# A change to a kernel

A Trainium2 kernel in raw Bass. Each change is traced through the code before it is run; then its result is given, and at the end why.

## The inputs

From the reference program:

~~~python
kernel_name = 'mk_perceiver_d1_seqx_r2_d00bf1'
~~~

The reference program's inputs, by name, type and shape:

~~~text
x: float32 [1, 512, 512]
ctx_1024: float32 [1, 8192, 512]
L0_xattn_Wq: float32 [512, 512]
L0_xattn_bq: float32 [512]
L0_xattn_Wk: float32 [512, 512]
L0_xattn_bk: float32 [512]
L0_xattn_Wv: float32 [512, 512]
L0_xattn_bv: float32 [512]
L0_xattn_Wo: float32 [512, 512]
L0_xattn_bo: float32 [512]
L0_attn_W_Q: float32 [512, 512]
L0_attn_W_K: float32 [512, 512]
L0_attn_W_V: float32 [512, 512]
L0_attn_W_O: float32 [512, 512]
L0_attn_q_ln_w: float32 [32]
L0_attn_q_ln_b: float32 [32]
L0_attn_k_ln_w: float32 [32]
L0_attn_k_ln_b: float32 [32]
L0_attn_sparse_W_V: float32 [16, 32, 128]
L0_attn_sparse_W_O: float32 [16, 128, 32]
L0_ffn_Wg: float32 [512, 8]
L0_ffn_W1: float32 [8, 512, 1024]
L0_ffn_b1: float32 [8, 1024]
L0_ffn_W2: float32 [8, 1024, 512]
L0_ffn_b2: float32 [8, 512]
~~~

## The kernel

This version passes the check below. Parts that the changes do not touch are left out, as marked.

~~~python
from contextlib import ExitStack
import concourse.bass as bass
from concourse import mybir
F32 = mybir.dt.float32
F32R = mybir.dt.float32r
BF16 = mybir.dt.bfloat16
U32 = mybir.dt.uint32
ALU = mybir.AluOpType
ACT = mybir.ActivationFunctionType
AX = mybir.AxisListType
P = 128
D = 512
DC = D // P
N = 512
NT = N // P
# ... lines 16 to 18 left out
KT = CH // P
H = 16
HD = D // H
HG = P // HD
G = H // HG
SCALE = HD ** -0.5
# ... lines 25 to 27 left out
E = 8
FF = 1024
FC = FF // P
NEG = -3.0e38
STK = 3 * HD
# ... lines 33 to 35 left out
RING = 3
BLOCKS = NCH // 2
PER_BLOCK = G * NT * 2
ITEMS = ([("k", 0), ("k", 1)]
# ... lines 40 to 47 left out
def allocators(nc, stack, tag):
    def sb(name, shape, dt=F32):
        return stack.enter_context(nc.sbuf_tensor(f"{tag}_{name}", shape, dt))
    def pb(name, shape, dt=F32):
        return stack.enter_context(nc.psum_tensor(f"{tag}_{name}", shape, dt))
    def sem(name):
        return stack.enter_context(nc.semaphore(f"{tag}_{name}"))
    return sb, pb, sem
# ... lines 56 to 60 left out
        mm = pe.matmul(out, left, right, start=(n == 0), stop=(n == 3 * len(a) - 1))
# ... lines 62 to 78 left out
def prepare(nc, c):
    c.spent = []
    with ExitStack() as stack:
        sb, pb, _ = allocators(nc, stack, "prep")
        def sem(name):
            c.spent.append(nc.alloc_semaphore(name=f"prep_{name}"))
# ... lines 85 to 91 left out
        hT = sb("hT", [P, DC, N])
        tp = [pb(f"tp{i}", [P, N]) for i in range(2)]
        qp = [pb(f"qp{i}", [P, N]) for i in range(2)]
        x_in, wq_in, wk_in, wv_in, small_in = (sem(n) for n in ("x_in", "wq_in", "wk_in", "wv_in", "small_in"))
        s_const, s_ident = sem("const"), sem("ident")
        s_stats, s_var, s_std, s_rstd, s_h = sem("stats"), sem("var"), sem("std"), sem("rstd"), sem("h")
        s_tp, s_hT, s_q, s_qT, s_qhi, s_qlo, s_whi, s_wlo = (
            sem(n) for n in ("tp", "hT", "q", "qT", "qhi", "qlo", "whi", "wlo"))
# ... lines 100 to 114 left out
        def _(pool):
            pool.memset(c.ident[:, :], 0.0).then_inc(s_ident, 1)
            pool.wait_ge(s_ident, 1)
            pool.affine_select(out=c.ident[:, :], in_=c.ident[:, :], compare_op=ALU.not_equal, fill=1.0,
# ... lines 119 to 126 left out
        def _(act):
# ... lines 128 to 131 left out
            for k in range(DC):
                act.wait_ge(s_tp, k + 1)
                act.activation(hT[:, k, :], tp[k % 2][:, :], ACT.Copy).then_inc(s_hT, 1)
            act.wait_ge(wk_in, 16)
            act.activation(c.wk_hi[:, :, :], w_raw["wk"][:, :, :], ACT.Copy).then_inc(s_whi, 1)
            act.wait_ge(small_in, 48)
            for g in range(G):
                act.wait_ge(s_q, g + 1)
                act.activation(h[:, g, :], qp[g % 2][:, :], ACT.Identity, bias=c.bq[:, g:g + 1]).then_inc(s_qT, 1)
                if g == 0:
                    act.wait_ge(wv_in, 16)
                    act.activation(c.wv_hi[:, :, :], w_raw["wv"][:, :, :], ACT.Copy).then_inc(s_whi, 1)
# ... lines 144 to 162 left out
        def _(pe):
            pe.wait_ge(s_ident, 2)
            pe.wait_ge(s_h, NT)
            for k in range(DC):
                if k >= 2:
                    pe.wait_ge(s_hT, k - 1)
                for t in range(NT):
                    mm = pe.transpose(tp[k % 2][:, t * P:(t + 1) * P], h[:, t, k * P:(k + 1) * P], c.ident[:, :])
# ... lines 171 to 188 left out
def layer_norm(dve, x, h, stats, mv, std, rstd, s_stats, s_var, s_std, s_rstd, s_h):
# ... lines 190 to 199 left out
    for t in range(NT):
        dve.tensor_scalar(h[:, t, :], x[:, t, :], mv[:, t, 0:1], rstd[:, t:t + 1],
                          ALU.subtract, ALU.mult).then_inc(s_h, 1)
def project_context(nc, c):
    STEPS = BLOCKS * PER_BLOCK
    FIRST = KT + 1
    WHOLE = 3 * DC
    WIDE, NARROW = WHOLE // 2, WHOLE // 3
    CUT = (WHOLE * (len(ITEMS) * KT - FIRST) - NARROW * (STEPS - 1)) // (WIDE - NARROW)
    ABS = 3
    kinds = [kind for kind, _ in ITEMS for _ in range(4)]
    def count(kind, o):
        return kinds[:o].count(kind)
    def begun(i):
        return WIDE * min(i, CUT) + NARROW * max(i - CUT, 0)
    def pieces(i):
        at, end = begun(i), min(begun(i + 1), WHOLE * (len(ITEMS) * KT - FIRST))
        while at < end:
            stop = min(end, at - at % WHOLE + WHOLE)
            yield FIRST + at // WHOLE, at % WHOLE, at % WHOLE + stop - at
            at = stop
    def finished(i):
        return [o for o, _, end in pieces(i - 1) if end == WHOLE] if i else []
    with ExitStack() as stack:
        sb, pb, _ = allocators(nc, stack, "ctx")
        used = []
        def sem(name):
            used.append(nc.alloc_semaphore(name=f"ctx_{name}"))
# ... lines 228 to 234 left out
        dif = pb("dif", [P, 2 * CH])
        tot = [pb(f"tot{i}", [P, 2 * CH]) for i in range(2)]
# ... lines 237 to 248 left out
        def _(sp):
# ... lines 250 to 252 left out
            def queries(half):
                for place_, part in ((0, f32(c.q_hi[:, :, :])), (1, f32(c.q_hi[:, :, :])), (2, c.q_lo)):
                    for j in range(HG):
                        heads = slice(H // 2 * half + j, H // 2 * half + H // 2, HG)
                        sp.dma_start(f32(c.stacks[HD * place_:HD * place_ + HD, heads, :]),
                                     part[HD * j:HD * j + HD, 2 * half:2 * half + 2, :]).then_inc(s_stack, 16)
            load(2)
            for o in range(4 * len(ITEMS)):
                kind, n = ITEMS[o // 4]
                at = o % 4
                if o % 4 == 2 and o // 4 + 3 < len(ITEMS):
                    load(o // 4 + 3)
                if at % 2 == 0 or n == 0 and kind == "k":
                    continue
                w, two = at // 2, slice(at - 1, at + 1)
                if kind == "k":
# ... lines 269 to 272 left out
                if at == 3 and o // 4 >= len(ITEMS) - RING and o // 4 < len(ITEMS) - 1:
# ... lines 274 to 295 left out
        def _(pe):
            def project(o, begin, end):
                kind, n = ITEMS[o // 4]
                b, at, out = o // 4 % RING, o % 4, proj[o % 2][:, :]
                if begin == 0:
                    if at == 0:
# ... lines 302 to 307 left out
                cols = slice(at * P, at * P + P)
                if kind == "k":
# ... lines 310 to 317 left out
            def scores(i, out, keys, done):
                m, g, t, half = place(i)
                for r in range(2):
                    rows = slice(HD * (2 * half + r), HD * (2 * half + r) + HD)
# ... lines 322 to 328 left out
            for i in range(STEPS):
                if i + 1 < STEPS:
# ... lines 331 to 339 left out
                if i + 1 < STEPS:
# ... lines 341 to 345 left out
        def _(act):
            def evacuate(o):
                kind, n = ITEMS[o // 4]
                at, bank = o % 4, proj[o % 2][:, :]
                act.wait_ge(s_out, o + 1)
                if kind == "k":
                    if n >= 2:
                        act.wait_ge(k_hi_out[n % 2][at // 2], 16 * (n // 2))
                        if n < 4:
                            act.wait_ge(s_pair0, 2 * at + 2)
                        else:
                            act.wait_ge(s_pair, 2 * (n // 2 - 1))
                    act.activation(k_hi[n % 2][:, at, :], bank, ACT.Identity, bias=c.bk[:, at:at + 1]).then_inc(k_hi_done, 1)
                else:
                    if n >= 1:
                        act.wait_ge(v_out[at // 2], 16 * n)
                    act.activation(v[:, :, at, :], bank.rearrange("p (g d) -> p g d", g=G), ACT.Copy).then_inc(v_done, 1)
            for o in range(4, FIRST):
                evacuate(o)
            for i in range(STEPS):
# ... lines 366 to 372 left out
        def _(dve):
            def low(o):
                kind, n = ITEMS[o // 4]
                at = o % 4
                if kind == "k":
                    if n >= 1:
                        dve.wait_ge(k_lo_out[at // 2], 16 * n)
                    dve.wait_ge(k_hi_done, count("k", o + 1))
                    dve.scalar_tensor_tensor(out=k_lo[:, at, :], in0=proj[o % 2][:, :], scalar=c.bk[:, at:at + 1],
                                             in1=f32(k_hi[n % 2][:, at, :]), op0=ALU.add, op1=ALU.subtract).then_inc(k_lo_done, 1)
                    if n == 1:
                        even, odd = f32(k_hi[0][:, at, :]), f32(k_hi[1][:, at, :])
                        dve.tensor_tensor(k_dif[0][:, at, :], even, odd, ALU.subtract).then_inc(s_pair0, 1)
                        dve.tensor_tensor(k_sum[0][:, at, :], even, odd, ALU.add).then_inc(s_pair0, 1)
            for o in range(4, FIRST):
                low(o)
            for i in range(STEPS):
# ... lines 390 to 392 left out
                for r in range(2):
                    at = (HG * g + 2 * half + r) * NT + t
                    dve.tensor_tensor_reduce(out=size[:, i % ABS, r * CH:(r + 1) * CH], in0=tot[i % 2][:, r * CH:(r + 1) * CH],
                                             in1=size[:, i % ABS, r * CH:(r + 1) * CH], scale=0.5, scalar=NEG,
                                             op0=ALU.add, op1=ALU.max, accum_out=best[:, at, m:m + 1]).then_inc(s_max, 1)
                for o in finished(i):
                    low(o)
            dve.wait_ge(s_max, 2 * STEPS)
            dve.tensor_reduce(c.neg[:, :, :].rearrange("p h t -> p (h t)"), best[:, :, :], AX.X, ALU.max).then_inc(s_best, 1)
            dve.wait_ge(s_best, 1)
def stack_copies(engine, stacks, part, place, s_copy):
    for j in range(HG):
        src, dst = part[HD * j:HD * j + HD, :, :], stacks[HD * place:HD * place + HD, j::HG, :]
        if engine.engine == mybir.EngineType.SP:
            engine.dma_start(f32(dst), src).then_inc(s_copy, 16)
        elif engine.engine == mybir.EngineType.Activation:
            engine.activation(dst, src, ACT.Copy).then_inc(s_copy, 1)
        else:
            engine.tensor_copy(dst, src).then_inc(s_copy, 1)
def attend_context(nc, c):
    CHUNKS = 3
    PER_G = NCH * KT
    TILES = G * PER_G
    SLOTS = 6
# ... lines 417 to 426 left out
    with ExitStack() as stack:
        sb, pb, sem = allocators(nc, stack, "att")
        kst = [sb(f"kst{b}", [STK + 2, HG, CH], F32R) for b in range(CHUNKS)]
        val = [sb(f"val{b}", [P, KT, P]) for b in range(CHUNKS)]
        pr = sb("pr", [P, SLOTS, HG, N])
        tot = [sb(f"tot{b}", [P, HG, N]) for b in range(2)]
        rs = sb("rs", [P, N])
        whole = sb("whole", [P, N])
        sc = [pb(f"sc{s}", [P, 2 * N]) for s in range(PAIRS)]
        o, den = pb("o", [P, N]), pb("den", [P, N])
# ... lines 437 to 440 left out
        s_rs, s_norm, s_out = sem("rs"), sem("norm"), sem("out")
# ... lines 442 to 447 left out
        xh = pr[:, (TILES - 2) % SLOTS - 2, :, :]
        banks = [sc[(2 * TILES - n) % PAIRS][:, half * N:(half + 1) * N] for n in (3, 2, 1) for half in range(2)]
        acc, tp = banks[0:NT], banks[NT:] + [o[:, :], den[:, :]]
        s_bo, bo_in = sem("bo"), sem("bo_in")
        s_mm, s_x, s_stats, s_rstd, s_var, s_std, s_h, s_tp, s_hT = (
            sem(n) for n in ("mm", "x", "stats", "rstd", "var", "std", "h", "tp", "hT"))
        block = stack.enter_context(nc.Block())
        s_shift, s_turned = sem("shift"), sem("turned")
        shift = c.yT[:, 0, :].rearrange("p (t w) -> p t w", w=P)
        stage, s_stage = c.yT[:, 1, :], sem("stage")
        parts = shift.rearrange("p t (j w) -> p j t w", w=HD)
        def turn(pe, out):
            for t in range(NT):
                mm = pe.transpose(out[:, t * P:(t + 1) * P], shift[:, t, :], c.ident[:, :])
            mm.then_inc(s_turned, 1)
        def take_row(engine, h, bank, done):
            j = h % HG
            src, dst = bank[HD * j:HD * j + 2, 0:N], c.stacks[MROW:MROW + 2, h, :]
            if engine.engine == mybir.EngineType.Activation:
                engine.activation(dst, src, ACT.Copy).then_inc(done, 1)
            else:
                engine.tensor_copy(dst, src).then_inc(done, 1)
        def weigh(engine, g):
            engine.tensor_tensor(c.aoT[:, g, :], whole[:, :], rs[:, :], ALU.mult).then_inc(s_norm, 1)
            engine.wait_ge(s_norm, g + 1)
            engine.tensor_scalar(c.aoT[:, g, :], c.aoT[:, g, :], c.bv[:, g:g + 1], None, ALU.add).then_inc(s_out, 1)
# ... lines 474 to 493 left out
        def _(sp):
            for m in range(G * NCH):
# ... lines 496 to 498 left out
                for row, part in ((0, 0), (1, 1), (2, 0)):
                    sp.dma_start(f32(kst[b][HD * row:HD * row + HD, :, :]),
                                 c.k_dram[chunk, g, part].rearrange("(j d) k -> d j k", j=HG)).then_inc(k_in[b], 16)
# ... lines 502 to 515 left out
        def _(pe):
# ... lines 517 to 521 left out
            def scores(pair):
                T, s = divmod(pair, 2)
                m, at = T // KT, T % KT * P
# ... lines 525 to 530 left out
                for r in range(2):
                    j = 2 * s + r
                    mm = pe.matmul(sc[pair % PAIRS][:, r * N:(r + 1) * N], kst[m % CHUNKS][:, j, at:at + P],
                                   c.stacks[0:STK + 2, HG * (T // PER_G) + j, :], start=True, stop=True)
                mm.then_inc(s_sc, 1)
            def weighted(T):
# ... lines 537 to 542 left out
                for j in range(HG):
                    at = slice(HD * j, HD * j + HD)
                    mm = pe.matmul(o[at, :], val[m % CHUNKS][:, T % KT, at], pr[:, T % SLOTS, j, :],
                                   start=first, stop=False, skip_group_check=True)
                mm.then_inc(s_pv, 1)
            def sums(b):
# ... lines 549 to 555 left out
                for j in range(HG):
                    mm = pe.matmul(den[HD * j:HD * j + HD, :], c.ones[:, :], tot[b % 2][:, j, :],
# ... lines 558 to 588 left out
            for t in range(NT):
                pe.wait_ge(s_h, t + 1)
                for k in range(DC):
                    mm = pe.transpose(tp[t][:, k * P:(k + 1) * P], xh[:, t, k * P:(k + 1) * P], c.ident[:, :])
                mm.then_inc(s_tp, 1)
        @block.scalar
        def _(act):
# ... lines 596 to 598 left out
            for T in range(TILES):
# ... lines 600 to 602 left out
                for s in range(2):
                    act.wait_ge(s_sc, 2 * T + s + 1)
                    act.activation(pr[:, T % SLOTS, 2 * s:2 * s + 2, :],
                                   sc[(2 * T + s) % PAIRS][:, :].rearrange("p (j q) -> p j q", j=2), ACT.Exp,
                                   scale=SCALE).then_inc(s_exp, 1)
            def turned_rows(t):
                act.wait_ge(s_tp, t + 1)
                act.activation(c.hT[:, :, t * P:(t + 1) * P], tp[t].rearrange("p (k q) -> p k q", k=DC),
                               ACT.Copy).then_inc(s_hT, 1)
# ... lines 612 to 619 left out
        def _(dve):
            def shifts(g):
                heads = slice(HG * g, HG * g + HG)
                dve.wait_ge(s_turned, g)
                dve.tensor_copy(parts[:, :, :, 0], f32(shift_hi[:, heads, :])).then_inc(s_shift, 1)
                dve.scalar_tensor_tensor(out=parts[:, :, :, 1], in0=c.neg[:, heads, :], scalar=-1.0, in1=f32(shift_hi[:, heads, :]),
                                         op0=ALU.mult, op1=ALU.subtract).then_inc(s_shift, 1)
            dve.memset(shift, 0.0).then_inc(s_shift, 1)
            dve.tensor_scalar(shift_hi[:, :, :], c.neg[:, :, :], -1.0, None, ALU.mult).then_inc(s_shift, 1)
# ... lines 629 to 633 left out
            def add(T):
# ... lines 635 to 639 left out
                if v == 1:
                    if b >= 2:
                        dve.wait_ge(s_sum, b - 1)
                    so_far = pr[:, (T - 1) % SLOTS, :, :]
# ... lines 644 to 646 left out
                dve.tensor_tensor(tot[b % 2][:, :, :], so_far, pr[:, T % SLOTS, :, :], ALU.add).then_inc(s_add, 1)
            def invert(g):
# ... lines 649 to 651 left out
                dve.reciprocal(rs[:, :], den[:, :]).then_inc(s_rs, 1)
# ... lines 653 to 683 left out
            def normalised(t):
# ... lines 685 to 687 left out
                dve.tensor_scalar(xh[:, t, :], c.x[:, t, :], mv[:, t, 0:1], rstd[:, t:t + 1],
                                  ALU.subtract, ALU.mult).then_inc(s_h, 1)
# ... lines 690 to 709 left out
def load_mixing(sp, c, s_mm):
    wv, wo = mixing_parts(c)
    for j in range(HG):
        sp.dma_start(wv[HD * j:HD * j + HD, :, :], c.dram["spVT"]).then_inc(c.mix_in, 16)
    sp.wait_ge(s_mm, NT)
    for i in range(2):
        part = c.dram["spOT"][:, HD // 2 * i:HD // 2 * i + HD // 2, :]
        for j in range(2 * HG):
            sp.dma_start(wo[i][H * j:H * j + H, :, :], part).then_inc(c.mix_in, 16)
# ... lines 719 to 722 left out
def load_affine(sp, c):
    for j in range(HG):
        sp.dma_start(c.aff[HD * j:HD * j + HD, :], c.dram["affine"]).then_inc(c.aff_in, 16)
def key_rows(engine, c, part, place, groups, done):
    for j in range(HG):
        src, dst = part[HD * j:HD * j + HD, groups, :], c.skst[HD * place:HD * place + HD, j::HG, :][:, groups, :]
        engine.dma_start(f32(dst), src).then_inc(done, 16)
def self_projections(nc, c):
    TILES = 2 * NT
    with ExitStack() as stack:
        sb, pb, sem = allocators(nc, stack, "sp")
# ... lines 734 to 742 left out
        raw = [pb(f"raw{n}", [P, D]) for n in range(TILES)]
        s_raw, s_total, s_mean, s_cen, s_sq, s_spread, s_var, s_std, s_rstd, s_nrm, s_tp, s_full, s_hi, s_lo, s_v, s_scaled = (
            sem(n) for n in ("raw", "total", "mean", "cen", "sq", "spread", "var", "std", "rstd", "nrm", "tp", "full", "hi",
# ... lines 746 to 749 left out
        def heads(ap):
            return ap.rearrange("p (h d) -> p h d", d=HD)
        def wide(ap):
            return ap.unsqueeze(2).broadcast_to([P, H, HD])
# ... lines 754 to 763 left out
        def _(pe):
# ... lines 765 to 769 left out
            def turn(n):
                pe.wait_ge(s_nrm, n + 1)
                for g in range(G):
                    mm = pe.transpose(raw[n][:, g * P:(g + 1) * P], cen[:, n % 3, g * P:(g + 1) * P], c.ident[:, :])
# ... lines 774 to 795 left out
        def _(dve):
            def spreads(n):
# ... lines 798 to 802 left out
                dve.tensor_scalar(std[:, n % 2, :], spread[:, n % 2, :], 1.0 / HD, EPS, ALU.mult, ALU.add).then_inc(s_var, 1)
            def centre(n):
# ... lines 805 to 807 left out
                dve.tensor_scalar(mean[:, n % 2, :], total[:, n, :], 1.0 / HD, None, ALU.mult).then_inc(s_mean, 1)
# ... lines 809 to 811 left out
                dve.tensor_tensor(heads(cen[:, n % 3, :]), heads(raw[n][:, :]), wide(mean[:, n % 2, :]),
                                  ALU.subtract).then_inc(s_cen, 1)
            def scale(n):
                dve.wait_ge(s_std, n + 1)
                dve.reciprocal(rstd[:, n % 2, :], std[:, n % 2, :]).then_inc(s_rstd, 1)
                dve.wait_ge(s_rstd, n + 1)
                dve.tensor_tensor(heads(cen[:, n % 3, :]), heads(cen[:, n % 3, :]), wide(rstd[:, n % 2, :]),
                                  ALU.mult).then_inc(s_nrm, 1)
            def low(n):
                kind, t = divmod(n, NT)
                at = slice(t * P, t * P + P)
                dve.wait_ge(s_hi, n + 1)
                dve.wait_ge(s_full, n + 1)
                dve.tensor_tensor(lo[kind][:, :, at], full[:, n % 2, :, :], f32(hi[kind][:, :, at]), ALU.subtract).then_inc(s_lo, 1)
            centre(0)
            for n in range(1, TILES):
                spreads(n - 1)
                centre(n)
                scale(n - 1)
                if n >= 3:
                    low(n - 3)
            spreads(TILES - 1)
            scale(TILES - 1)
            for n in range(TILES - 3, TILES):
                low(n)
            dve.wait_ge(s_lo, TILES)
        @block.scalar
        def _(act):
            def root(n):
                act.wait_ge(s_var, n + 1)
                act.activation(std[:, n % 2, :], std[:, n % 2, :], ACT.Sqrt).then_inc(s_std, 1)
            def square(n):
                if n >= 1:
                    act.wait_ge(s_spread, n)
                act.wait_ge(s_cen, n + 1)
                act.activation(sq[:, :], cen[:, n % 3, :], ACT.Square).then_inc(s_sq, 1)
            def affine(n):
                kind, t = divmod(n, NT)
                col = 2 * kind
                act.wait_ge(s_tp, n + 1)
                src = raw[n][:, :].rearrange("p (g q) -> p g q", g=G)
                act.activation(hi[kind][:, :, t * P:t * P + P], src, ACT.Identity,
                               scale=c.aff[:, col:col + 1], bias=c.aff[:, col + 1:col + 2]).then_inc(s_hi, 1)
                if n >= 2:
                    act.wait_ge(s_lo, n - 1)
                act.activation(full[:, n % 2, :, :], src, ACT.Identity,
                               scale=c.aff[:, col:col + 1], bias=c.aff[:, col + 1:col + 2]).then_inc(s_full, 1)
            act.wait_ge(c.aff_in, 16 * HG)
            act.activation(c.aff[:, 0:2], c.aff[:, 0:2], ACT.Copy, scale=SCALE).then_inc(s_scaled, 1)
            act.wait_ge(s_scaled, 1)
            for n in range(TILES):
                if n:
                    root(n - 1)
                square(n)
                if n >= 2:
                    affine(n - 2)
            root(TILES - 1)
            affine(TILES - 2)
            act.wait_ge(s_v, 1)
            act.activation(c.sval[:, 0, :], raw[0][:, :], ACT.Copy).then_inc(s_val, 1)
            affine(TILES - 1)
            act.wait_ge(s_hi, TILES)
            key_rows(act, c, f32(hi[1][:, :, :]), 2, slice(0, 1), c.s_copy[0])
            for t in range(1, NT):
                act.wait_ge(s_v, t + 1)
                act.activation(c.sval[:, t, :], raw[t][:, :], ACT.Copy).then_inc(s_val, 1)
            act.wait_ge(s_val, NT)
        @block.gpsimd
        def _(pool):
            pool.wait_ge(s_lo, TILES)
            key_rows(pool, c, f32(lo[1]), 1, slice(0, 1), c.s_copy[2])
# ... lines 883 to 890 stand in the diff
        pr = [c.swqT[:, :, :], c.swkT[:, :, :]]
        den = sb("den", [P, G, STEPS])
        inv = sb("inv", [P, G, STEPS])
        vm = sb("vm", [P, H])
# ... lines 895 to 907 stand in the diff
        block = stack.enter_context(nc.Block())
        SPOTS = HG * HG
        SHORT = N // H
        def place(i):
            g, r = divmod(i, STEPS)
            return g, r // HG, r % HG
        def spot(g, n):
# ... lines 915 to 928 stand in the diff
                key_rows(sp, c, part, at, slice(1, G), c.s_copy[1])
        @block.tensor
        def _(pe):
            def whole(i):
                g, t, j = place(i)
                if i >= FULL:
                    pe.wait_ge(s_exp, i - FULL + 1)
                if i == STEPS:
                    pe.wait_ge(c.s_copy[1], 16 * HG * 3)
                pe.matmul(full[i % FULL][:, :], c.stacks[0:STK, HG * g + j, t * P:(t + 1) * P], c.skst[0:STK, HG * g + j, :],
# ... lines 939 to 967 stand in the diff
            for i in range(FULL - 1):
                whole(i)
            for i in range(ALL):
# ... lines 971 to 982 stand in the diff
                act.wait_ge(s_tp, i + 1)
# ... lines 984 to 995 stand in the diff
                if i >= KEPT:
                    act.wait_ge(s_tp, i - KEPT + 1)
                act.activation(prob[:, i % KEPT, :], full[i % FULL][:, :], ACT.Exp, bias=c.neg[:, HG * g + j, t:t + 1],
# ... lines 999 to 1010 stand in the diff
        def _(pool):
            wv, wo = mixing_parts(c)
            pool.memset(c.mix_bv[:, :], 0.0).then_inc(s_bv, 1)
            pool.wait_ge(c.mix_in, 16 * 5 * HG)
            done = add_up(pool, om[:, 0:HD // 2], wo[0], room, s_om, 0)
            pool.wait_ge(s_om, done)
            done = add_up(pool, om[:, HD // 2:], wo[1], room, s_om, done)
            pool.wait_ge(s_om, done)
            done = add_up(pool, vm[:, :], wv, room, s_om, done)
            pool.wait_ge(s_om, done)
            pool.tensor_scalar(om[:, :], om[:, :], 1.0 / TOPM, None, ALU.mult).then_inc(s_om, 1)
            pool.wait_ge(s_om, done + 1)
            pool.wait_ge(s_bv, 1)
            for j in range(HG):
                rows_ = slice(HD * j, HD * j + HD)
                pool.tensor_scalar(c.mix_bv[rows_, H * j:H * j + H], vm[rows_, :], 1.0 / TOPM, None, ALU.mult).then_inc(s_bv, 1)
                pool.wait_ge(s_bv, 2 + j)
            bo = c.mix_bo
            for half in range(2):
                rows_ = slice(64 * half, 64 * half + 64)
                pool.tensor_copy(bo[rows_, :, :], om[rows_, :].unsqueeze(1).broadcast_to([64, HG, HD])).then_inc(s_bo, 1)
                pool.wait_ge(s_bo, 3 * half + 1)
                pool.affine_select(out=bo[rows_, :, :], in_=bo[rows_, :, :], compare_op=ALU.is_ge, fill=0.0, base=0,
                                   pattern=[[-H, HG], [0, HD]], channel_multiplier=1).then_inc(s_bo, 1)
                pool.wait_ge(s_bo, 3 * half + 2)
                pool.affine_select(out=bo[rows_, :, :], in_=bo[rows_, :, :], compare_op=ALU.is_ge, fill=0.0, base=H - 1,
                                   pattern=[[H, HG], [0, HD]], channel_multiplier=-1).then_inc(s_bo, 1)
# ... lines 1038 to 1050 stand in the diff
        def _(dve):
            def highest(i):
                g, t, j = place(i)
                dve.wait_ge(s_full, i + 1)
                dve.tensor_reduce(c.neg[:, HG * g + j, t:t + 1], full[i % FULL][:, :], AX.X, ALU.max, negate=True).then_inc(s_max, 1)
            def move(i):
                dve.wait_ge(s_tp, i + 1)
# ... lines 1058 to 1064 stand in the diff
                dve.wait_ge(s_inv, g + 1)
                if g >= 2:
                    dve.wait_ge(s_rs, g - 1)
                dve.tensor_copy(wide[:, g % 2, :].rearrange("p (n d) -> p n d", d=HD),
# ... lines 1069 to 1092 stand in the diff
    with ExitStack() as stack:
        sb, pb, sem = allocators(nc, stack, "mix")
        flat = c.hT
        blank = sb("blank", [P, D])
        z = sb("z", [P, 2, N])
        left = sb("left", [P, 2, N])
        best = sb("best", [P, 2, 8])
        zs = sb("zs", [P, 2, N])
        stats = sb("stats", [P, NT, 6])
        mv = sb("mv", [P, NT, 2])
        std = sb("std", [P, NT])
        rstd = sb("rstd", [P, NT])
        zp = [pb(f"zp{i}", [P, N]) for i in range(2)]
        yp = [pb(f"yp{i}", [P, N]) for i in range(2)]
        acc = pb("acc", [P, NT, D])
        tp = [bank[:, :].rearrange("p (k q) -> p k q", k=DC) for bank in (*zp, *yp)]
        s_zp, s_z, s_zs, s_y, s_yT, s_round, s_blank, s_wiped = (
            sem(n) for n in ("zp", "z", "zs", "y", "yT", "round", "blank", "wiped"))
        s_mm, s_stats, s_var, s_std, s_rstd, s_x, s_h, s_tp, s_hT = (
            sem(n) for n in ("mm", "stats", "var", "std", "rstd", "x", "h", "tp", "hT"))
        iota = sb("iota", [P, E])
        edges = sb("edges", [P, 3, E])
        shifted = sb("shifted", [P, E])
        below = sb("below", [P, E, 3, E])
        earlier = sb("earlier", [P, P])
        every = sb("every", [P, P])
        big = sb("big", [P, NT])
        ex = sb("ex", [P, NT, E])
        su = sb("su", [P, NT])
        ri = sb("ri", [P, NT])
        prob = sb("prob", [P, NT, E])
        top = sb("top", [P, NT, 8])
        idx = sb("idx", [P, NT, 8], U32)
        idf = sb("idf", [P, NT, 8])
        pick = sb("pick", [P, 2, NT, E])
        mask = sb("mask", [P, NT, E])
        score = sb("score", [P, NT, E])
        two = sb("two", [P, NT])
        rt = sb("rt", [P, NT])
        more = sb("more", [P, 3, E])
        extra = sb("extra", [P, E])
        reach = sb("reach", [P, E, 3, E])
        ahead = sb("ahead", [P, E])
        move = sb("move", [P, E])
        late = sb("late", [P, NT, E])
        place = sb("place", [P, NT, E])
        spots = sb("spots", [P, 2, NT, E])
        mine = sb("mine", [P, NT, E])
        lg = acc[:, :, 0:E]
        rank = zp[0][:, 0:(NT + 1) * E].rearrange("p (t e) -> p t e", t=NT + 1)
        count = rank[:, NT, :]
        turned = yp[0]
        s_lg, s_step, s_exp, s_set, s_mask, s_rank, s_score, s_turned, s_scT = (
            sem(n) for n in ("lg", "step", "exp", "set", "mask", "rank", "score", "turned", "scT"))
        s_sub, s_slot = sem("sub"), sem("slot")
        block = stack.enter_context(nc.Block())
        @block.sync
        def _(sp):
            sp.dma_start(c.wg[:, :, :], c.dram["Wg"].rearrange("(k p) e -> p k e", p=P)).then_inc(c.gate_in, 16)
            sp.dma_start(c.b2[:, :], c.dram["b2"]).then_inc(c.gate_in, 16)
            sp.dma_start(c.b1[:, :, :], c.dram["b1"]).then_inc(c.gate_in, 16)
            for e in range(AHEAD):
                sp.dma_start(c.w1[e][:, :, :], c.dram["W1"][e].rearrange("(k p) f -> p k f", p=P)).then_inc(c.in1[e], 16)
                if e < 2:
                    sp.dma_start(c.w2[e][:, :, :], c.dram["W2"][e].rearrange("(k p) d -> p k d", p=P)).then_inc(c.in2[e], 16)
            sp.wait_ge(s_blank, 1)
            sp.dma_start(c.rows_dram.rearrange("(n p) d -> p n d", p=P),
                         blank[:, :].unsqueeze(1).broadcast_to([P, E + SPILL, D])).then_inc(s_wiped, 16)
# ... lines 1161 to 1165 left out
        def _(pe):
# ... lines 1167 to 1169 left out
            for t in range(NT):
                pe.matmul(acc[:, t, :], c.ident[:, :], c.x[:, t, :], start=True, stop=False, skip_group_check=True)
# ... lines 1172 to 1188 left out
            def turn(t):
                pe.wait_ge(s_h, t + 1)
                for k in range(DC):
                    mm = pe.transpose(tp[t][:, k, :], c.h[:, t, k * P:(k + 1) * P], c.ident[:, :])
# ... lines 1193 to 1213 left out
            for t in range(NT):
                mm = pe.transpose(turned[0:E, t * P:(t + 1) * P], score[:, t, :], c.ident[:, :])
            mm.then_inc(s_turned, 1)
        @block.scalar
        def _(act):
            for i in range(2):
                act.wait_ge(s_zp, 2 * i + 2)
                act.activation(z[:, i, :], zp[i][:, :], ACT.Copy).then_inc(s_z, 1)
            for b in range(G):
                act.wait_ge(s_y, b + 1)
                act.activation(c.yT[:, b, :], yp[b % 2][:, :], ACT.Copy).then_inc(s_yT, 1)
            def turned_rows(t):
                act.wait_ge(s_tp, t + 1)
                act.activation(c.hT[:, :, t * P:(t + 1) * P], tp[t], ACT.Copy).then_inc(s_hT, 1)
            for t in range(NT):
                act.wait_ge(s_stats, 2 * t + 1)
                act.activation(c.x[:, t, :], acc[:, t, :], ACT.Copy).then_inc(s_x, 1)
# ... lines 1231 to 1238 left out
            act.activation(c.scT[:, :], turned[0:E, :], ACT.Copy).then_inc(s_scT, 1)
            act.wait_ge(s_scT, 1)
        @block.vector
        def _(dve):
# ... lines 1243 to 1262 left out
            def keep(i):
                dve.wait_ge(s_round, struck[i])
                dve.scalar_tensor_tensor(out=zs[:, i, :], in0=left[:, i, :], scalar=NEG, in1=z[:, i, :],
                                         op0=ALU.is_equal, op1=ALU.mult).then_inc(s_zs, 1)
# ... lines 1267 to 1288 left out
            def normalised(t):
# ... lines 1290 to 1293 left out
                dve.tensor_scalar(c.h[:, t, :], c.x[:, t, :], mv[:, t, 0:1], rstd[:, t:t + 1],
                                  ALU.subtract, ALU.mult).then_inc(s_h, 1)
# ... lines 1296 to 1308 left out
            def wide(ap):
# ... lines 1310 to 1318 left out
            dve.tensor_tensor(ex[:, :, :], lg[:, :, :], wide(big[:, :]), ALU.subtract).then_inc(s_sub, 1)
# ... lines 1320 to 1322 left out
            step(dve.tensor_tensor(prob[:, :, :], ex[:, :, :], wide(ri[:, :]), ALU.mult))
            tops = [go(dve.max(out=top[:, t, :], in_=prob[:, t, :])) for t in range(NT)]
            for t in range(NT):
                dve.wait_ge(s_step, tops[t])
                indexed = go(dve.max_index(out=idx[:, t, :], in_max=top[:, t, :], in_values=prob[:, t, :]))
# ... lines 1328 to 1338 left out
            go(dve.tensor_tensor(c.share[:, :, :], pairs(top), rt[:, :].unsqueeze(1).broadcast_to([P, 2, NT]), ALU.mult))
            dve.wait_ge(s_mask, 1)
            step(dve.tensor_tensor(mine[:, :, :], prob[:, :, :], mask[:, :, :], ALU.mult))
            dve.tensor_tensor(score[:, :, :], mine[:, :, :], wide(rt[:, :]), ALU.mult).then_inc(s_score, 1)
            dve.wait_ge(s_rank, 1)
            step(dve.tensor_tensor(more[:, :, :], count.unsqueeze(1).broadcast_to([P, 3, E]), edges[:, :, :], ALU.is_gt))
            reached = go(dve.tensor_tensor(reach[:, :, :, :], more[:, :, :].unsqueeze(1).broadcast_to([P, E, 3, E]),
                                           below[:, :, :, :], ALU.mult))
# ... lines 1347 to 1349 left out
            placed = go(dve.scalar_tensor_tensor(out=place[:, :, :], in0=tall(iota[:, :]), scalar=128.0, in1=rank[:, 0:NT, :],
                                                 op0=ALU.mult, op1=ALU.add))
            dve.wait_ge(s_step, led)
            moved = go(dve.scalar_tensor_tensor(out=move[:, :], in0=ahead[:, :], scalar=128.0, in1=shifted[:, :],
                                                op0=ALU.mult, op1=ALU.add))
# ... lines 1355 to 1357 left out
            step(dve.scalar_tensor_tensor(out=late[:, :, :], in0=rank[:, 0:NT, :], scalar=128.0, in1=tall(move[:, :]),
                                          op0=ALU.is_ge, op1=ALU.mult))
            dve.wait_ge(s_step, placed)
            step(dve.tensor_tensor(place[:, :, :], place[:, :, :], late[:, :, :], ALU.add))
            step(dve.tensor_tensor(spots[:, :, :, :], pick[:, :, :, :], both(place[:, :, :]), ALU.mult))
# ... lines 1363 to 1386 left out
def experts(nc, c):
    TILES = E + SPILL
    KEPT = TILES - 2
    with ExitStack() as stack:
        sb, pb, sem = allocators(nc, stack, "ex")
# ... lines 1392 to 1403 left out
        hp = [pb(f"hp{i}", [P, FC, P]) for i in range(2)]
        yp = [pb(f"yp{i}", [P, D]) for i in range(2)]
        tx = pb("tx", [P, DC, P])
        spare = pb("spare", [P, D])
# ... lines 1408 to 1411 left out
        own, *part = [c.aoT[:, n, :].rearrange("p (t q) -> p t q", q=P) for n in range(3)]
# ... lines 1413 to 1417 left out
        s_own, s_bias, s_plus, s_step, s_part, s_turn, s_back, s_last, s_full = (
            sem(n) for n in ("own", "bias", "plus", "step", "part", "turn", "back", "last", "full"))
# ... lines 1420 to 1459 left out
        def _(pool):
# ... lines 1461 to 1464 left out
            for b in range(2):
                pool.wait_ge(y_out[b], 16 * ((KEPT + 1 - b) // 2))
# ... lines 1467 to 1476 left out
        def _(pe):
            def turn_rows(tau):
# ... lines 1479 to 1481 left out
                for k in range(DC):
                    mm = pe.transpose(tx[:, k, :], xin[tau % XIN][:, k * P:(k + 1) * P], c.ident[:, :])
# ... lines 1484 to 1496 left out
            def turn_shares(n):
# ... lines 1498 to 1501 left out
                for t in range(NT):
                    mm = pe.transpose(tx[:, t, :], part[n][:, t, :], c.ident[:, :])
                mm.then_inc(s_turn, 1)
            def join(n):
                tau = KEPT + n
# ... lines 1507 to 1559 left out
        def _(act):
            for tau in range(TILES):
# ... lines 1562 to 1569 left out
                for f in range(FC):
                    half, at = divmod(f, FC // 2)
                    if at == 0:
                        act.wait_ge(s_hp, 2 * tau + half + 1)
                    act.activation(hid[tau % 2][:, f, :], hp[tau % 2][:, f, :], ACT.Relu, bias=b1[:, f, :]).then_inc(s_hid, 1)
                if tau + 1 < TILES:
# ... lines 1576 to 1578 left out
                    for q in range(4):
                        fs = slice(QUARTER * q, QUARTER * q + QUARTER)
                        act.activation(w2_hi[:, fs, :], w2[tau % 2][:, fs, :], ACT.Copy).then_inc(s_hid, 1)
        @block.vector
        def _(dve):
# ... lines 1584 to 1612 left out
            def shares(n):
                step(dve.tensor_scalar(off[:, :, :], c.where[:, :, :], float(P * (KEPT + n)), None, ALU.subtract))
                for t in range(NT):
                    step(dve.tensor_scalar(part[n][:, t, :], c.number[:, :], off[:, 0, t:t + 1], c.share[:, 0, t:t + 1],
                                           ALU.is_equal, ALU.mult))
                    step(dve.tensor_scalar(own[:, t, :], c.number[:, :], off[:, 1, t:t + 1], c.share[:, 1, t:t + 1],
                                           ALU.is_equal, ALU.mult))
                    step(dve.tensor_tensor(part[n][:, t, :], part[n][:, t, :], own[:, t, :], ALU.add))
                dve.sem_inc(s_part, 1)
# ... lines 1622 to 1647 left out
            for tau in range(TILES):
# ... lines 1649 to 1660 left out
                if tau in (2, 3):
                    shares(tau - 2)
            for t in range(NT):
                dve.wait_ge(g_in[t], 32)
                for k in range(2):
# ... lines 1666 to 1669 left out
                    dve.scalar_tensor_tensor(out=c.x[:, t, :], in0=gy[:, 2 * t + k, :], scalar=c.share[:, k, t:t + 1],
                                             in1=c.x[:, t, :], op0=ALU.mult, op1=ALU.add).then_inc(s_x, 1)
# ... lines 1672 to 1676 left out
def perceiver_layer(nc, dram):
# ... lines 1678 to 1683 left out
    with ExitStack() as whole:
        sb, pb, sem = allocators(nc, whole, "g")
        c.ident = sb("ident", [P, P])
        c.ones = sb("ones", [P, HD])
        c.x = sb("x", [P, NT, D])
        c.hT = sb("hT", [P, DC, N])
        c.bq, c.bk, c.bv = sb("bq", [P, DC]), sb("bk", [P, DC]), sb("bv", [P, DC])
        c.neg = sb("neg", [P, H, NT])
        c.stacks = sb("stacks", [P, H, N], F32R)
        with ExitStack() as first:
            sb, pb, sem = allocators(nc, first, "f")
            c.q_hi, c.q_lo = sb("q_hi", [P, G, N], F32R), c.hT
# ... lines 1696 to 1703 left out
            c.proj = [pb(f"proj{i}", [P, CH]) for i in range(2)]
# ... lines 1705 to 1711 left out
        with ExitStack() as own:
            sb, pb, sem = allocators(nc, own, "o")
            c.swoT = sb("swoT", [P, DC, D])
            c.aoT = sb("aoT", [P, G, N])
            c.yT = sb("yT", [P, G, N])
            c.mix_bv, c.mix_bo = sb("mix_bv", [P, HG * H]), sb("mix_bo", [P, HG, HD])
# ... lines 1718 to 1720 left out
            with ExitStack() as attention:
                sb, pb, sem = allocators(nc, attention, "a")
# ... lines 1723 to 1726 left out
                c.skst = sb("skst", [STK + 2, H, N], F32R)
                c.sval = sb("sval", [P, NT, D])
                c.own_hi = [sb(f"own_hi{n}", [P, G, N], F32R) for n in range(2)]
                c.own_pr = sb("own_pr", [P, 2, HG, N])
# ... lines 1731 to 1734 left out
            with ExitStack() as ffn:
                sb, pb, sem = allocators(nc, ffn, "m")
# ... lines 1737 to 1749 left out
                c.share = sb("share", [P, 2, NT])
                c.where = sb("where", [P, 2, NT])
                c.number = sb("number", [P, P])
                c.scT = sb("scT", [E, N])
# ... lines 1754 to 1756 left out
def kernel(**inputs):
# ... lines 1758 to 1780 left out
    dram = {n: nc.dram_tensor(f"in_{n}", v.shape, _mybir.dt.from_np(v.dtype), kind="ExternalInput").ap()
            for n, v in arrays.items()}
    dram["out"] = nc.dram_tensor("out_0", (N, D), F32, kind="ExternalOutput").ap()
    perceiver_layer(nc, dram)
    r = _run(nc, [{f"in_{n}": v for n, v in arrays.items()}], core_ids=[0])
    return r.results[0]["out_0"].reshape(1, N, D)
~~~

## The check

Each version is built for the chip and then run in the instruction-level simulator with its race detector on. The run must end, and the outputs must be finite and agree with the reference within bounds. A version can fail by a data race, a semaphore race, a deadlock, NaN or inf, wrong values, a read of memory that it has not written, or a refusal by the build. The simulator fills memory that was never written with NaN and refuses most reads of bytes that still belong to an earlier tile.

## Change 1, to the kernel above

~~~diff
--- before.py
+++ after.py
@@ -883,8 +883,10 @@
 def self_attend(nc, c):
     STEPS = HG * NT
     ALL = G * STEPS
-    FULL = 3
+    FULL = 4
     KEPT = 3
+    BANKS = 3
+    LATE = 2
     with ExitStack() as stack:
         sb, pb, sem = allocators(nc, stack, "sa")
         prob = sb("prob", [P, KEPT, N])
@@ -895,13 +897,12 @@
         om = sb("om", [P, HD])
         held = sb("held", [P, 2, N])
         wide = sb("wide", [P, 2, N])
-        share = sb("share", [P, N])
+        share = sb("share", [P, 2, N])
         room = sb("room", [P, 2, N])[:, :, :].rearrange("p n (h m) -> p (n h) m", m=TOPM // 2)
         flat = c.hT
         full = [pb(f"full{n}", [P, N]) for n in range(FULL)]
-        tp = [pb(f"tp{n}", [P, N]) for n in range(2)]
-        o = [pb(f"o{n}", [P, N]) for n in range(2)]
-        rs = pb("rs", [P, N])
+        tp = [pb(f"tp{n}", [P, N]) for n in range(BANKS)]
+        o = pb("o", [P, N])
         s_full, s_max, s_exp, s_tp, s_even, s_odd, s_pv, s_inv, s_rs, s_wide, s_share, s_take = (
             sem(n) for n in ("full", "max", "exp", "tp", "even", "odd", "pv", "inv", "rs", "wide", "share", "take"))
         s_om, s_bv, s_bo, s_place, s_late, s_moved = (sem(n) for n in ("om", "bv", "bo", "place", "late", "moved"))
@@ -915,14 +916,31 @@
             j, i = divmod(n, HG)
             rows_in, rows_out = slice(HD * j, HD * j + HD), slice(HD * i, HD * i + HD)
             out = flat[rows_out, :, :].rearrange("d b (t g j) -> d b t g j", g=G, j=HG)[:, :, :, g, j]
-            return out, held[rows_in, g % 2, :].rearrange("d (b i t) -> d b i t", i=HG, t=SHORT)[:, :, i, :]
+            parts = [ap[rows_in, g % 2, :].rearrange("d (b i t) -> d b i t", i=HG, t=SHORT)[:, :, i, :] for ap in (held, share)]
+            return out, *parts
         def by_vector(i):
-            return i % HG == HG - 1
+            return i % HG == 1
         def moved_out(engine, i):
             if by_vector(i):
                 engine.wait_ge(s_odd, i // HG + 1)
             else:
-                engine.wait_ge(s_even, (HG - 1) * (i // HG) + i % HG + 1)
+                engine.wait_ge(s_even, (HG - 1) * (i // HG) + (1, 1, 2, 3)[i % HG])
+        turned = []
+        for i in range(ALL):
+            turned.append(("head", i))
+            if i % STEPS == LATE and i > STEPS:
+                turned.append(("share", i // STEPS - 1))
+        turned.append(("share", G - 1))
+        def bank(kind, n):
+            return tp[turned.index((kind, n)) % BANKS]
+        def bank_free(engine, kind, n):
+            at = turned.index((kind, n)) - BANKS
+            if at >= 0:
+                kind, n = turned[at]
+                if kind == "head":
+                    moved_out(engine, n)
+                else:
+                    engine.wait_ge(s_share, n + 1)
         @block.sync
         def _(sp):
             for part, at in ((f32(c.own_hi[1][:, :, :]), 0), (f32(c.own_hi[1][:, :, :]), 2), (f32(c.own_lo[1]), 1)):
@@ -939,29 +957,27 @@
                           start=True, stop=True).then_inc(s_full, 1)
             def turn(i):
                 pe.wait_ge(s_exp, i + 1)
-                if i >= 2:
-                    moved_out(pe, i - 2)
+                bank_free(pe, "head", i)
                 for u in range(NT):
-                    mm = pe.transpose(tp[i % 2][:, u * P:(u + 1) * P], prob[:, i % KEPT, u * P:(u + 1) * P], c.ident[:, :])
+                    mm = pe.transpose(bank("head", i)[:, u * P:(u + 1) * P], prob[:, i % KEPT, u * P:(u + 1) * P], c.ident[:, :])
                 mm.then_inc(s_tp, 1)
             def weighted(unit):
                 g, t = divmod(unit, NT)
-                for j in (HG - 2, HG - 1):
+                for j in (1, HG - 1):
                     moved_out(pe, HG * unit + j)
-                if t == 0 and g >= 2:
-                    pe.wait_ge(s_take, g - 1)
+                if t == 0 and g >= 1:
+                    pe.wait_ge(s_take, g)
                 for u in range(NT):
                     for j in range(HG):
                         at = slice(HD * j, HD * j + HD)
-                        mm = pe.matmul(o[g % 2][at, t * P:(t + 1) * P], c.sval[:, u, P * g + HD * j:P * g + HD * j + HD],
+                        mm = pe.matmul(o[at, t * P:(t + 1) * P], c.sval[:, u, P * g + HD * j:P * g + HD * j + HD],
                                        pr[unit % 2][:, j, u * P:(u + 1) * P], start=(u == 0), stop=(u == NT - 1))
                 mm.then_inc(s_pv, 1)
             def shares(g):
                 pe.wait_ge(s_wide, g + 1)
-                if g:
-                    pe.wait_ge(s_share, g)
+                bank_free(pe, "share", g)
                 for t in range(NT):
-                    mm = pe.transpose(rs[:, t * P:(t + 1) * P], wide[:, g % 2, t * P:(t + 1) * P], c.ident[:, :])
+                    mm = pe.transpose(bank("share", g)[:, t * P:(t + 1) * P], wide[:, g % 2, t * P:(t + 1) * P], c.ident[:, :])
                 mm.then_inc(s_rs, 1)
             pe.wait_ge(c.s_copy[0], 16 * HG * 5)
             pe.wait_ge(c.s_copy[2], 16 * HG)
@@ -971,12 +987,12 @@
                 if i + FULL - 1 < ALL:
                     whole(i + FULL - 1)
                 turn(i)
+                if i % STEPS == LATE and i > STEPS:
+                    shares(i // STEPS - 1)
                 if i % HG == 1 and i > HG:
                     weighted(i // HG - 1)
-                if i % STEPS == 2 and i > STEPS:
-                    shares(i // STEPS - 1)
+            shares(G - 1)
             weighted(G * NT - 1)
-            shares(G - 1)
         @block.scalar
         def _(act):
             def move(i):
@@ -984,12 +1000,12 @@
                 unit = i // HG
                 if unit >= 2:
                     act.wait_ge(s_pv, unit - 1)
-                act.activation(pr[unit % 2][:, i % HG, :], tp[i % 2][:, :], ACT.Copy).then_inc(s_even, 1)
+                act.activation(pr[unit % 2][:, i % HG, :], bank("head", i)[:, :], ACT.Copy).then_inc(s_even, 1)
             def shares(g):
                 act.wait_ge(s_rs, g + 1)
-                if g:
-                    act.wait_ge(s_take, g)
-                act.activation(share[:, :], rs[:, :], ACT.Copy).then_inc(s_share, 1)
+                if g >= 2:
+                    act.wait_ge(s_place, SPOTS * (g - 1))
+                act.activation(share[:, g % 2, :], bank("share", g)[:, :], ACT.Copy).then_inc(s_share, 1)
             for i in range(ALL):
                 g, t, j = place(i)
                 act.wait_ge(s_max, i + 1)
@@ -999,12 +1015,13 @@
                                accum_out=den[:, g, HG * t + j:HG * t + j + 1]).then_inc(s_exp, 1)
                 if i and not by_vector(i - 1):
                     move(i - 1)
-                if i % STEPS == 4 and i > STEPS:
+                if i % STEPS == LATE + 1 and i > STEPS:
                     shares(i // STEPS - 1)
+            move(ALL - 1)
             shares(G - 1)
             act.wait_ge(s_take, G)
             for n in range(6, 12):
-                out, values = spot(G - 1, n)
+                out, values, _ = spot(G - 1, n)
                 act.activation(out, values, ACT.Copy).then_inc(s_moved, 1)
             act.wait_ge(s_moved, 6)
         @block.gpsimd
@@ -1038,13 +1055,14 @@
                 pool.wait_ge(s_bo, 3 * half + 3)
             for g in range(G - 1):
                 pool.wait_ge(s_take, g + 1)
+                pool.wait_ge(s_share, g + 1)
                 for n in range(SPOTS):
-                    out, values = spot(g, n)
-                    pool.tensor_copy(out, values).then_inc(s_place, 1)
+                    out, values, part = spot(g, n)
+                    pool.tensor_tensor(out, values, part, ALU.mult).then_inc(s_place, 1)
                     pool.wait_ge(s_place, SPOTS * g + n + 1)
             pool.wait_ge(s_take, G)
             for n in range(12, SPOTS):
-                out, values = spot(G - 1, n)
+                out, values, _ = spot(G - 1, n)
                 pool.tensor_copy(out, values).then_inc(s_place, 1)
                 pool.wait_ge(s_place, SPOTS * (G - 1) + n - 11)
         @block.vector
@@ -1058,7 +1076,7 @@
                 unit = i // HG
                 if unit >= 2:
                     dve.wait_ge(s_pv, unit - 1)
-                dve.tensor_copy(pr[unit % 2][:, i % HG, :], tp[i % 2][:, :]).then_inc(s_odd, 1)
+                dve.tensor_copy(pr[unit % 2][:, i % HG, :], bank("head", i)[:, :]).then_inc(s_odd, 1)
             def invert(g):
                 dve.wait_ge(s_exp, STEPS * (g + 1))
                 dve.reciprocal(inv[:, g, :], den[:, g, :]).then_inc(s_inv, 1)
@@ -1069,24 +1087,26 @@
                                 inv[:, g, :].unsqueeze(2).broadcast_to([P, STEPS, HD])).then_inc(s_wide, 1)
             def take(g):
                 dve.wait_ge(s_pv, NT * (g + 1))
-                dve.wait_ge(s_share, g + 1)
                 if g >= 2:
                     dve.wait_ge(s_place, SPOTS * (g - 1))
-                dve.tensor_tensor(held[:, g % 2, :], o[g % 2][:, :], share[:, :], ALU.mult).then_inc(s_take, 1)
+                if g < G - 1:
+                    dve.tensor_copy(held[:, g % 2, :], o[:, :]).then_inc(s_take, 1)
+                else:
+                    dve.wait_ge(s_share, g + 1)
+                    dve.tensor_tensor(held[:, g % 2, :], o[:, :], share[:, g % 2, :], ALU.mult).then_inc(s_take, 1)
             for n in range(ALL):
                 highest(n)
-                if n >= 3 and by_vector(n - 3):
-                    move(n - 3)
-                if n % STEPS == 2 and n > STEPS:
+                if n >= 4 and by_vector(n - 4):
+                    move(n - 4)
+                if n % STEPS == LATE and n > STEPS:
                     invert(n // STEPS - 1)
-                if n % STEPS == 9 and n > STEPS:
+                if n % STEPS == 8 and n > STEPS:
                     take(n // STEPS - 1)
-            move(ALL - 1)
             invert(G - 1)
             take(G - 1)
             dve.wait_ge(s_take, G)
             for n in range(6):
-                out, values = spot(G - 1, n)
+                out, values, _ = spot(G - 1, n)
                 dve.tensor_copy(out, values).then_inc(s_late, 1)
             dve.wait_ge(s_late, 6)
 def mix_and_route(nc, c):
~~~

### Trace

1. The diff, hunk by hunk.
- Constants: `FULL` goes from 3 to 4; `BANKS = 3` and `LATE = 2` are new.
- Buffers: `share` becomes `[P, 2, N]`; `tp` has 3 banks; `o` is one bank; `rs` is gone.
- `spot` also returns a view of `share`; `by_vector` becomes `i % HG == 1`; `moved_out` gets a new count for `s_even`.
- New: the list `turned`, with `bank` and `bank_free`, which rotate heads and shares through `tp`.
- PE: `turn` and `shares` use these; the wait on `s_take` changes; `shares` now precedes `weighted`, at the tail too.
- ACT: `move` reads `bank`, `shares(g)` writes slot `g % 2`, shares run at `LATE + 1`, and `move(ALL - 1)` is added at the end.
- Pool: the placement multiplies `held` by `share`, with a new wait on `s_share`.
- DVE: `move` reads `bank`; `take` copies for g < 3; the loop uses lag 4 and `take` at remainder 8; `move(ALL - 1)` is removed.

2. Sizes. P = 128, D = 512 and H = 16 give HD = 32, HG = 4, G = 4. NT = 4, so STEPS = 16 and ALL = 64. PSUM tensors here: 4 `full` + 3 `tp` + 1 `o` = 8 banks of 2 KiB, against 3 + 2 + 2 + 1 = 8 before. The Trainium skill's PSUM page gives 8 banks per partition, so this fits. SBUF grows by 2 KiB per partition; the total cannot be formed from the printed lines.

3. `full` ring. `whole(i)` waits `s_exp >= i - 3` and writes bank `i % 4`. exp(i - 4) supplies that count, and exp itself waits for `s_max`, so the DVE reduction of the old contents is over as well. PE issues whole(0..2), then whole(i + 3) in trip i. The rotation closes.

4. Counts in `moved_out`. ACT moves remainders 0, 2, 3; DVE moves remainder 1. For i = 4: 3*1 + 1 = 4, the fourth ACT move. For i = 6 the count is 5, for i = 7 it is 6. For i = 5, `s_odd >= 2`. The tuple's second entry is never used. These thresholds match the intended issue order on both engines.

5. `tp` rotation. `turned` holds head 0..18, share 0 (index 19), head 19 (index 20), and so on, with share 1 after head 34 and share 2 after head 50, then share 3 last. PE issues turn(i) and then `shares(i // STEPS - 1)` at remainder 2, in the same order. First trips: turn(3) uses bank 0 and waits for head 0, `s_even >= 1`. turn(4) waits for head 1, `s_odd >= 1`. DVE does move(1) at n = 5 after highest(5); whole(5) was issued in PE trip 2 and needs only `s_exp >= 2`. No cycle there.

6. Middle trips around the first share. At n = 18 DVE inverts group 0 and writes `wide`. PE trip 18 runs shares(0) after turn(18), waiting for head 16 as the entry three places back. ACT runs shares(0) in its trip 19 after exp(19) and move(18). turn(21) is index 22 and waits for index 19, `s_share >= 1`. That is supplied in time.

7. Single `o` bank. Could weighted(4) be stuck on `s_take >= 1`? It stands in PE trip 21. take(0) stands at DVE n = 24, after highest(24). whole(24) is issued in trip 21 before weighted(4), and needs `s_exp >= 21`, which does not depend on weighted(4). take(0) needs `s_pv >= 4`, from weighted(3) in trip 17. So the wait is met, and PE does not overwrite `o` while DVE reads it.

8. Two slots of `share` and `held`. ACT shares(2) waits `s_place >= 16`, shares(3) waits 32; take(2) and take(3) have the same bounds. Pool waits on both `s_take` and `s_share` before reading group g. Its operands are `flat`, `held` and `share`, all SBUF, which is legal for that engine. For g = 3, take multiplies on DVE and the last placement only copies. Values and ordering agree.

9. The last DVE trips. Which trip performs the final vector move? The loop reads `if n >= 4 and by_vector(n - 4): move(n - 4)`. With `by_vector` at remainder 1 the moved heads are 1 at n = 5, 5 at n = 9, ..., 57 at n = 61. Head 61 also has 61 % 4 = 1, but it would need n = 65, and `range(ALL)` stops at n = 63.

10. Is head 61 moved elsewhere? After the loop the diff removes `move(ALL - 1)` from DVE and puts nothing in its place; the next lines are `invert(G - 1)` and `take(G - 1)`. On ACT the loop reads `if i and not by_vector(i - 1): move(i - 1)`, so at i = 62 head 61 is skipped. The added ACT `move(ALL - 1)` is head 63. The earlier code moved remainder 3 with lag 3, so its one leftover was 63, which the removed line handled. With remainder 1 and lag 4 the leftover is 61, and no line handles it.

11. Final semaphore values. `s_odd` is incremented only in DVE's `move`: heads 1, 5, ..., 57 give 15 increments. The whole DVE loop and its tail are printed in the diff, so no unseen line supplies a sixteenth.

12. Who waits for 16? `turned` has 64 heads + 4 shares = 68 entries. The final share is index 67, three back is index 64. Heads 61, 62, 63 stand at 64, 65, 66, so `bank_free(pe, "share", 3)` becomes `moved_out(pe, 61)`, that is `s_odd >= 16`. PE stops in `shares(G - 1)`. Behind it, `weighted(15)` asks for the same count through `moved_out(pe, 4 * 15 + 1)`.

13. Do turns 62 and 63 hang before that? turn(62) is index 65 and waits for index 62, head 59, an ACT move. turn(63) waits for head 60, also ACT. weighted(14) in trip 61 waits for head 57, `s_odd >= 15`, which is met at n = 61; highest(61) needs whole(61), issued in trip 58. So PE reaches the tail and blocks there.

14. Consequences. ACT does move(63), then shares(3) waits `s_rs >= 4`, which PE never posts. DVE finishes invert(3) and stops in take(3) at `s_pv >= 16`. Pool waits `s_take >= 4` after its groups. All four engines stand still.

15. Weighing. The ring, share and `o` accesses are ordered by the waits in steps 3 to 8, and no race or bank conflict was found before the tail. The missing vector move of head 61 is certain on every schedule: `s_odd` ends at 15 while PE needs 16. The forecast is a hang at the end of the self-attention block.

Verdict before the run: it deadlocks (chance of passing: 2 in 100).

### Result

The version deadlocked.

~~~text
DeadlockException: Deadlock detected!
simulate(): machine quiescent with 17 timeline(s) still parked — deadlock:
  Core 0: PE is stuck at I-13535 (Matmult, kernel.py:980): sa_odd (Sem138) is 15 and must be >= 16. Everything found on this core that adds to it has run; DVE I-14272 (TensorCopy, kernel.py:1079) is the last in program order.
  Core 0: PL is stuck at I-14076 (TensorCopy, kernel.py:1066): sa_take (Sem183) is 3 and must be >= 4. DVE I-14285 (TensorTensor, kernel.py:1096) would add 1, but comes 1 instruction after I-14284, where DVE
~~~

## Trying a fix

Steps 9 to 12 found it: `sa_odd` is 15 against 16 at PE's Matmult of line 980, because head 61 has no vector move. Pool's `sa_take` of 3 against 4 follows, as step 14 describes; the cut message ends before DVE's own wait.

~~~diff
--- before.py
+++ after.py
@@ -1103,4 +1103,5 @@
                 if n % STEPS == 8 and n > STEPS:
                     take(n // STEPS - 1)
+            move(ALL - HG + 1)
             invert(G - 1)
             take(G - 1)
~~~

`move(61)` raises `s_odd` to 16 before `shares(3)` and `weighted(15)` need it. It waits for turn(61), which depends on head 58's ACT move, and for `s_pv >= 14`, supplied in PE trip 57, so no cycle appears. Group 3 then proceeds through `invert(3)`, both shares and `take(3)`. No buffer or semaphore is added. A race in the tail that the hang concealed is the remaining risk, and none shows in the counts. Chance of passing: 93 in 100.

The patched version passed the check.

The run confirms that the missing sixteenth vector move was all that kept the block from ending, and no race in the tail had been hidden behind the hang; the patched version was not run on a chip. The patch cures the fault and gives up no part of the change and no overlap that the design needs. Behind `invert(G - 1)` the line would serve as well, since that call waits only for the exps, for its own reciprocal and for `s_rs >= 2`, and none of these needs head 61's move. No other leftover head shows.

## Why change 1 failed

A wait for a count that no instruction ever supplies holds its engine for good; the rule comes from the code and the message. Before the change the leftover of the vector loop was head 63, and `move(ALL - 1)` behind the loop cleared it. A chip would hang as well (not run), since the Trainium skill's page on debugging hangs lists unsatisfiable semaphore waits among the causes.

The trace in hindsight. The forecast of a deadlock was right, by the real cause. Steps 9 to 12 decided it and hold, and step 12 named the very wait that the message prints. The patched version passing also supports steps 3 to 8 on the ring, the single `o` and the two `share` slots, in the simulator only. The SBUF total in step 2 rested on left-out lines; the build accepted it.

To carry over. When a lagged loop's lag or the residue that selects its items changes, list which items the loop leaves over on each engine and match every one to a tail call before comparing the final semaphore count with the last wait.
